# A change to a kernel

A Trainium2 kernel in raw Bass. Each change is traced through the code before it is run; then its result is given, and at the end why.

## The inputs

From the reference program:

~~~python
kernel_name = 'mk_lm_tower_d2_tok_ids768_r4_334291'
~~~

The reference program's inputs, by name, type and shape:

~~~text
x: int32 [2, 1024]
L0_tok_basin_coords: float32 [32000, 64]
L0_tok_proj_w: float32 [192, 64]
L0_tok_norm_w: float32 [192]
L0_attn_Wq: float32 [192, 12, 16]
L0_attn_bq: float32 [12, 16]
L0_attn_Wk: float32 [192, 12, 16]
L0_attn_bk: float32 [12, 16]
L0_attn_Wv: float32 [192, 12, 16]
L0_attn_bv: float32 [12, 16]
L0_attn_Wo: float32 [12, 16, 192]
L0_attn_bo: float32 [192]
L0_ffn_Ws: float32 [192, 8]
L0_ffn_bs: float32 [8]
L0_ffn_W1: float32 [8, 192, 768]
L0_ffn_b1: float32 [8, 768]
L0_ffn_W2: float32 [8, 768, 192]
L0_ffn_b2: float32 [8, 192]
L1_attn_W_in: float32 [192, 768]
L1_attn_b_in: float32 [768]
L1_attn_conv_w: float32 [384, 1, 4]
L1_attn_conv_b: float32 [384]
L1_attn_W_x: float32 [384, 32]
L1_attn_b_x: float32 [32]
L1_attn_W_dt: float32 [384, 384]
L1_attn_b_dt: float32 [384]
L1_attn_W_out: float32 [384, 192]
L1_attn_b_out: float32 [192]
L1_ffn_ln1_g: float32 [192]
L1_ffn_ln1_b: float32 [192]
L1_ffn_in_w: float32 [576, 192]
L1_ffn_in_b: float32 [576]
L1_ffn_out_w: float32 [192, 192]
L1_ffn_out_b: float32 [192]
L1_ffn_mlp_w1: float32 [192, 768]
L1_ffn_mlp_b1: float32 [768]
L1_ffn_mlp_w2: float32 [768, 192]
L1_ffn_mlp_b2: float32 [192]
L1_ffn_ln2_g: float32 [192]
L1_ffn_ln2_b: float32 [192]
L1_ffn_gate_w: float32 [4, 192]
L1_ffn_gate_b: float32 [4]
L1_ffn_exp_w1: float32 [4, 192, 768]
L1_ffn_exp_b1: float32 [4, 768]
L1_ffn_exp_w2: float32 [4, 768, 192]
L1_ffn_exp_b2: float32 [4, 192]
~~~

## The kernel

This version passes the check below. Parts that the changes do not touch are left out, as marked.

~~~python
from contextlib import ExitStack
import concourse.bass as bass
from concourse import mybir
F32 = mybir.dt.float32
BF16 = mybir.dt.bfloat16
F16 = mybir.dt.float16
I32 = mybir.dt.int32
ALU = mybir.AluOpType
ACT = mybir.ActivationFunctionType
AX = mybir.AxisListType.X
P = 128
B, S, D = 2, 1024, 192
T = B * S
DC, DH = 2, 96
G = 512
NG = T // G
NB = T // P
VOCAB, BASIN = 32000, 64
HEADS, HD = 12, 16
NH = B * HEADS
NO = 34
TERMS = 6
KA = TERMS * HD
KM = KA + 3
FF, FC = 768, 6
E0, E1 = 8, 4
TOPK = (1, 2)
R = 256
NT = [(T * k - E) // R + E for k, E in zip(TOPK, (E0, E1))]
DI, IC = 384, 3
NS = 8
C96 = {}
for _n in ("bq0", "bk0", "ln1_g", "ln1_b", "bq1", "bk1", "ln2_g", "ln2_b"):
    C96[_n] = 2 * len(C96)
N96 = 2 * len(C96)
C128 = {"b_in": 0, "conv_b": 3, "conv_w": 6, "mlp_b1": 18}
N128 = 24
ROW = {"bv0": 0, "bv1": D, "bo0": 2 * D, "bo1": 3 * D, "b_out": 4 * D, "mlp_b2": 5 * D, "norm_w": 6 * D, "bs": 7 * D, "gb": 7 * D + E0}
NROW = 7 * D + E0 + E1
RECURRING = [
    "counted", "slots_ready", "tile_experts", "xt_evac", "tile_turned", "y_evac", "y_stored0", "y_stored1", "combined",
    "b2_added", "b2_weighted", "bo_added", "cxT_ready", "cx_turned", "k_taken", "max_whole", "exp_router", "gates", "gates_rows",
    "gates_turned", "kq_0", "kq_1", "kq_2", "kq_3", "ln_done", "ln_dve", "ln_root", "ln_scaled", "ln_turned",
    "ln_var", "lo_d", "lo_p", "logits", "max_part", "max_split",  "max_turned", "mlp_added",
    "mlp_b2_added", "mlp_down", "mlp_gcol", "mlp_gelu", "mlp_up", "mlp_w0", "mlp_w1", "mlp_v0", "mlp_v1", "mrow_0", "mrow_1", "mrow_2",
    "mrow_3", "norm_done", "rc_ready", "o_evac", "o_turned", "pv_done", "qk_evac", "qk_hi", "qk_lo",
    "qk_mid", "qk_projected", "qk_rest", "qk_stored00", "qk_stored01", "qk_stored10", "qk_stored11", "router_dve", "shifted", "sk_done", "sq_done", "v_evac", "v_hi",
# ... lines 48 to 54 stand in the diff
    def __call__(self, ins):
        self.n += 1
        ins.then_inc(self.sem, 1)
        self.eng.wait_ge(self.sem, self.base + self.n)
def build(nc, A, out, stop):
    ctx = ExitStack()
    with ctx:
        def sb(name, shape, dt):
            return ctx.enter_context(nc.sbuf_tensor(name, shape, dt))
        sems = {}
        def sem(name):
            if name not in sems:
                sems[name] = ctx.enter_context(nc.semaphore(name))
            return sems[name]
        for name in RECURRING:
            sem(name)
        numbers = [sems[name].num for name in RECURRING]
        assert numbers == list(range(numbers[0], numbers[0] + len(numbers)))
        def clear(k):
            def wait(eng):
                eng.wait_ge(sem("cleared"), k)
            return dict(sp=lambda e: e.sem_clear(range(numbers[0], numbers[-1] + 1)).then_inc(sem("cleared"), 1),
                        pe=wait, act=wait, dve=wait, pool=wait)
        def dram(name, shape, dt):
            return nc.dram_tensor(name, shape, dt, kind="Internal").ap()
        ps = [ctx.enter_context(nc.psum_tensor(f"bank{i}", [P, 512], F32)) for i in range(0)]
        PS = ctx.enter_context(nc.psum_tensor("PS", [P, 8, 512], F32))
        H = sb("H", [P, NB, D], F32)
        XN = sb("XN", [DH, DC, T], F32)
        c96 = sb("c96", [DH, N96], F32)
        c128 = sb("c128", [P, N128], F32)
        rows = sb("rows", [P, NROW], F32)
        ident = sb("ident", [P, P], F32)
        zrow = sb("zrow", [P, D], F32)
        epsc = sb("epsc", [P, 2], F32)
        projT = sb("projT", [BASIN, D], F32)
        wqkv = [sb(f"wqkv{l}", [DH, DC, 3 * D], F32) for l in range(2)]
        wo = [sb(f"wo{l}", [DH, DC, D], F32) for l in range(2)]
        wr = [sb(f"wr{l}", [DH, DC, E], F32) for l, E in enumerate((E0, E1))]
        b2 = [sb(f"b2{l}", [E, D], F32) for l, E in enumerate((E0, E1))]
        join = sb("join", [P, NO], F32)
        upper = sb("upper", [P, P], F32)
        ones = sb("ones", [P, P], F32)
        smask = sb("smask", [P, 2, P], F32)
        iota = sb("iota", [P, max(NT)], F32)
        order = sb("order", [P, E0], F32)
        w_in = sb("w_in", [DH, DC, DI + NS], F32)
        w_x = sb("w_x", [P, IC, 72], F32)
        b_x = sb("b_x", [72, 1], F32)
        b_z = sb("b_z", [NS, 1], F32)
        w_out = sb("w_out", [NS, D], F32)
        ssum = sb("ssum", [P, 2, NS], F32)
        ARENA = 37700
        arena = sb("arena", [P, ARENA], F32)
        cur = [0]
        def at(shape, dt, reset=None):
            if reset is not None:
                cur[0] = reset
            n = 1
            for s in shape[1:]:
                n *= s
            words = n if dt in (F32, I32) else (n + 1) // 2
            o = cur[0]
            cur[0] += words
            assert cur[0] <= ARENA, (cur[0], ARENA)
            v = arena[0:shape[0], o:o + words]
            if dt != F32:
                v = v.bitcast(dt)
            if len(shape) > 2:
                names = "abcdef"[:len(shape) - 1]
                v = v.rearrange(f"p ({' '.join(names)}) -> p {' '.join(names)}", **{k: s for k, s in zip(names, shape[1:])})
            return v
        idx_in = at([P, NB], I32, 0)
        idx_f = at([P, NB], F32)
        idx_w = at([P, NB], F32)
        idx = at([P, NB], I32)
        emb = at([P, NB, BASIN], F32)
        embT = at([BASIN, T], F32)
        sq_e = at([P, D], F32)
        ms_e = at([P, NB], F32)
# ... lines 135 to 142 left out
        KQ = [[at([KM, S], BF16) for _ in range(4)] for _ in range(2)]
# ... lines 144 to 148 left out
        OS = at([P, 2, S], F32)
# ... lines 150 to 153 left out
        W1s = at([DH, 2, DC, FF], F32, 4096)
# ... lines 155 to 157 left out
        GC = at([P, 2, NB], F32)
# ... lines 159 to 177 left out
        XTT = at([DH, 2, DC, R], F32)
# ... lines 179 to 184 left out
        XC = at([P, IC, B, S + 3], F32, 4096)
        XV = at([P, IC, T], F32)
        XS = at([P, IC, T], F32)
# ... lines 188 to 191 left out
        REP = [at([P, S], F32) for _ in range(4)]
        UU = at([P, S], F32)
        HH = at([P, S], F32)
# ... lines 195 to 198 left out
        CXT = at([DH, DC, T], F32, mark)
        PR = at([P, 8, S], F32, mark)
        LO = at([P, 8, S], F16)
        parts = at([DH, 2, 3, DC, T], BF16, mark)
        QK = [[dram(f"{n}parts{l}", [NH, 3, HD, S], BF16) for n in "kq"] for l in range(2)]
# ... lines 204 to 208 left out
            s = sem("phase_left")
# ... lines 210 to 213 left out
        LOADS = [(c96[:, :], A["c96"]), (c128[:, :], A["c128"]), (rows[:, :], A["rows"]),
# ... lines 215 to 227 left out
        def embed_dve(v):
# ... lines 229 to 233 left out
            c(v.tensor_scalar(idx_w[:, :], idx_in[:, :], 0.0, float(VOCAB), ALU.is_lt, ALU.mult))
            c(v.tensor_tensor(idx_f[:, :], idx_in[:, :], idx_w[:, :], ALU.add))
            v.tensor_scalar(idx[:, :], idx_f[:, :], 0.0, float(VOCAB - 1), ALU.max, ALU.min).then_inc(sem("idx_ready"), 1)
            consts_loaded(v)
            for g in range(NG):
# ... lines 239 to 246 left out
            for b in range(NB):
                last = v.scalar_tensor_tensor(H[:, b, :], H[:, b, :], rr_e[:, b:b + 1], rows[:, o:o + D], ALU.mult, ALU.mult)
# ... lines 249 to 253 left out
        def embed_pe(pe):
            consts_loaded(pe)
            for g in range(NG):
# ... lines 257 to 267 left out
        def embed_act(act):
# ... lines 269 to 273 left out
            act.activation(rr_e[:, :], ms_e[:, :], ACT.Sqrt, bias=epsc[:, 1:2], scale=1.0 / D).then_inc(sem("rms_root"), 1)
        def ln_dve(v, n):
# ... lines 276 to 284 left out
            for b in range(NB):
                v.tensor_scalar(XT[:, b, :], H[:, b, :], MV[:, b, 0:1], RI[:, b:b + 1], ALU.subtract, ALU.mult)\
                 .then_inc(sem("ln_scaled"), 1)
        def ln_act(act, n, gain=None, bias=None):
            act.wait_ge(sem("ln_var"), 1)
            act.activation(RS[:, :], MV[:, :, 1], ACT.Sqrt, bias=epsc[:, 0:1]).then_inc(sem("ln_root"), 1)
            for j in range(NG * DC):
                g, k = j // DC, j % DC
                act.wait_ge(sem("ln_turned"), j + 1)
                dst, src = XN[:, k, g * G:(g + 1) * G], PS[0:DH, j, :]
                if gain is None:
                    ins = act.activation(dst, src, ACT.Copy)
                else:
                    ins = act.activation(dst, src, ACT.Identity, scale=c96[:, C96[gain] + k:C96[gain] + k + 1],
                                         bias=c96[:, C96[bias] + k:C96[bias] + k + 1])
                ins.then_inc(sem("ln_done"), 1)
        def ln_pe(pe, n):
            for j in range(NG * DC):
                g, k = j // DC, j % DC
                for q in range(4):
                    b = 4 * g + q
                    pe.wait_ge(sem("ln_scaled"), b + 1)
                    last = pe.transpose(PS[0:DH, j, q * P:(q + 1) * P], XT[:, b, k * DH:(k + 1) * DH], ident[:, :])
                last.then_inc(sem("ln_turned"), 1)
        NJ = 4 * NG
        def job(j):
            return 2 * (j // 8) + j % 2, j // 2 % 2, j // 4 % 2
        def qkv_pe(pe, l, n):
            for j in range(NJ):
                g, qk, ch = job(j)
                pe.wait_ge(sem("ln_done"), max(2 * g + 2, min(j, 3) + 1))
                if j >= 4:
                    pe.wait_ge(sem("qk_evac"), j - 3)
                col = (1 - qk) * D + ch * DH
                for k in range(DC):
# ... lines 320 to 322 left out
            for b in range(NB):
                if b >= 4:
                    pe.wait_ge(sem("v_evac"), b - 3)
                for k in range(DC):
# ... lines 327 to 329 left out
        def qkv_dve(v, l):
            for j in range(NJ + 1):
                if j < NJ:
                    g, qk, ch = job(j)
# ... lines 334 to 336 left out
                    o = C96[("bk", "bq")[qk] + str(l)] + ch
                    v.tensor_scalar(q32[:, j % 4, :], PS[0:DH, j % 4, :], c96[:, o:o + 1], (1.0, HD ** -0.5)[qk],
                                    ALU.add, ALU.mult).then_inc(sem("qk_evac"), 1)
# ... lines 340 to 344 left out
            for b in range(NB):
# ... lines 346 to 349 left out
                v.tensor_tensor(v32[:, b % 4, :], PS[:, 4 + b % 4, 0:D], rows[:, o:o + D], ALU.add).then_inc(sem("v_evac"), 1)
        def part(j, n):
            g, qk, ch = job(j)
            return parts[:, qk, n, ch, g * G:(g + 1) * G]
# ... lines 354 to 368 left out
        def qkv_pool(pool, l):
            pool.wait_ge(sem("ln_scaled"), NB)
# ... lines 371 to 387 left out
            for b in range(NB):
                last = pool.tensor_tensor(H[:, b, :], H[:, b, :], rows[:, o:o + D], ALU.add)
            last.then_inc(sem("bo_added"), 1)
        def qkv_sp(sp, l):
            for b in range(B):
                for ch in range(DC):
                    sp.wait_ge(sem("qk_lo"), 4 * (2 * b + ch + 1))
                    h0 = b * HEADS + 6 * ch
                    for qk in range(2):
                        for n in range(3):
                            sp.dma_start(QK[l][qk][h0:h0 + 6, n], parts[:, qk, n, ch, b * S:(b + 1) * S])\
                              .then_inc(sem(f"qk_stored{b}{ch}"), 16)
# ... lines 400 to 402 left out
        LO_AT = {"p": slice(0, 768), "d": slice(768, S)}
        LO_LAST = {"p": slice(0, 384), "d": slice(384, S)}
# ... lines 405 to 415 left out
        def turn_cx(pe, j):
            g, k = j // DC, j % DC
# ... lines 418 to 503 left out
        def copy_cx(act, j):
            g, k = j // DC, j % DC
# ... lines 506 to 562 left out
        def attn_dve(v, l):
# ... lines 564 to 594 left out
            def normalise(i, pair):
# ... lines 596 to 600 left out
                v.tensor_tensor(cx_at(i, pair).rearrange("p k (h d) -> p k h d", h=2), OT[:, :, 0:32].rearrange("p k (h d) -> p k h d", h=2),
                                RC[:, :, :].unsqueeze(3).broadcast_to([P, 8, 2, HD]), ALU.mult).then_inc(sem("norm_done"), 1)
# ... lines 603 to 629 left out
        def attn_sp(sp, l):
            def load(i, h):
                for qk in range(2):
# ... lines 633 to 636 left out
                    row = 0
                    for n in range(3):
                        t = 3 - n
                        a = src[n:n + 1].broadcast_to([t, HD, S]) if qk else src[0:t]
                        sp.dma_start(KQ[qk][h % 4][row:row + t * HD, :], a).then_inc(sem(f"kq_{h % 4}"), 16)
                        row += t * HD
# ... lines 643 to 664 left out
        def wo_pe(pe, l):
            pe.wait_ge(sem("norm_done"), NH // 2)
            for j in range(4, NG * DC):
                turn_cx(pe, j)
            for b in range(NB):
# ... lines 670 to 673 left out
                for k in range(DC):
                    last = pe.matmul(PS[:, CX_BANK[b % 8], 0:D], CXT[:, k, b * P:(b + 1) * P], wo[l][:, k, :], start=k == 0, stop=k == 1)
                last.then_inc(sem("wo_projected"), 1)
        def wo_act(act, l):
            for j in range(4, NG * DC):
                copy_cx(act, j)
        def wo_dve(v, l):
            v.wait_ge(sem("bo_added"), 1)
            for b in range(NB):
                v.wait_ge(sem("wo_projected"), b + 1)
                v.tensor_tensor(H[:, b, :], PS[:, CX_BANK[b % 8], 0:D], H[:, b, :], ALU.add).then_inc(sem("wo_added"), 1)
        def router_pe(pe, l, n):
            E = (E0, E1)[l]
            pe.wait_ge(sem("ln_done"), NG * DC)
            for b in range(NB):
                for k in range(DC):
# ... lines 690 to 705 left out
        def router_act(act, l):
# ... lines 707 to 711 left out
            for g in range(NG):
# ... lines 713 to 715 left out
        def router_dve(v, l):
# ... lines 717 to 723 left out
            def largest(m, out_sel):
                c(v.tensor_reduce(m, lg, AX, ALU.max))
                c(v.tensor_tensor(out_sel, lg, wide(m), ALU.is_equal))
                c(v.tensor_tensor(out_sel, out_sel, rank, ALU.mult))
# ... lines 728 to 731 left out
            c(v.tensor_tensor(lg, PS[:, 0, 0:NB * E].rearrange("p (b e) -> p b e", e=E),
                              rows[:, o:o + E].unsqueeze(1).broadcast_to([P, NB, E]), ALU.add))
# ... lines 734 to 736 left out
            else:
                c(v.scalar_tensor_tensor(lg, sel[:, 0], -3.0e38, lg, ALU.mult, ALU.add))
# ... lines 739 to 746 left out
            c(v.tensor_tensor_scan(INC[:, :], smask[:, l, :], CNT[:, :], 0.0, ALU.mult, ALU.add))
            c(v.tensor_scalar(TI[:, te], inc[:, :, KB - 1], float(R - 1), None, ALU.add))
            c(v.tensor_scalar(TI[:, te], TI[:, te], 8, None, ALU.logical_shift_right))
            c(v.tensor_copy(TF[:, te], TI[:, te]))
            c(v.tensor_tensor_scan(TINC[:, te], ones[:, te], TF[:, te], 0.0, ALU.mult, ALU.add))
            c(v.tensor_tensor(TB[:, te], TINC[:, te], TF[:, te], ALU.subtract))
            c(v.tensor_scalar(TB[:, te], TB[:, te], float(R), None, ALU.mult))
            c(v.tensor_tensor(inc, inc, cnt, ALU.subtract))
            c(v.tensor_tensor(inc, inc, TB[:, te].unsqueeze(2).broadcast_to([P, E, KB]), ALU.add))
            c(v.tensor_tensor(pos, PS[:, 1, 0:P].rearrange(eb, e=E), inc, ALU.add))
            c(v.tensor_tensor(pos, pos, SELF[:, :].rearrange(eb, e=E), ALU.mult))
            c(v.tensor_reduce(SLF[:, 0:KB], POS[:, :].rearrange("p (e b) -> p b e", e=E), AX, ALU.add))
# ... lines 759 to 762 left out
            c(v.tensor_reduce(TEF[:, 0:nt], GE[:, 0:nt, te], AX, ALU.add))
            v.tensor_scalar(TE[:, 0:nt], TEF[:, 0:nt], float(E - 1), None, ALU.min).then_inc(sem("tile_experts"), 1)
            v.wait_ge(sem("exp_router"), 1)
            if l == 0:
                c(v.tensor_reduce(t2[:, :], ex, AX, ALU.add))
                c(v.reciprocal(GK[:, 0, :], t2[:, :]))
                v.tensor_tensor(gt, sel[:, 0], wide(GK[:, 0, :]), ALU.mult).then_inc(sem("gates"), 1)
            else:
                c(v.tensor_scalar(t1[:, :], t2[:, :], 1.0, None, ALU.add))
                c(v.reciprocal(GK[:, 0, :], t1[:, :]))
                c(v.tensor_tensor(GK[:, 1, :], t2[:, :], GK[:, 0, :], ALU.mult))
                c(v.tensor_tensor(ex, sel[:, 1], wide(GK[:, 1, :]), ALU.mult))
                c(v.tensor_tensor(l2, sel[:, 0], wide(GK[:, 0, :]), ALU.mult))
                v.tensor_tensor(gt, ex, l2, ALU.add).then_inc(sem("gates"), 1)
            for b in range(NB):
                v.wait_ge(sem("b2_weighted"), b + 1)
                v.tensor_tensor(H[:, b, :], PS[:, 5 + b % 3, 0:D], H[:, b, :], ALU.add).then_inc(sem("b2_added"), 1)
# ... lines 780 to 844 left out
        def moe_pe(pe, l):
            def turn(i, x):
# ... lines 847 to 850 left out
                for k in range(DC):
# ... lines 852 to 854 left out
            def up(i, x):
# ... lines 856 to 858 left out
                for f in range(FC):
# ... lines 860 to 862 left out
                    for k in range(DC):
# ... lines 864 to 875 left out
            pe.wait_ge(sem("gates_rows"), NG)
# ... lines 877 to 887 left out
        def moe_act(act, l, gain=None, bias=None):
            def evac(i, x):
# ... lines 890 to 893 left out
                dst, src = XTT[:, s, :, :], PS[0:DH, s, :].rearrange("p (k n) -> p k n", k=DC)
                if gain is None:
                    ins = act.activation(dst, src, ACT.Copy)
                else:
                    for k in range(DC):
                        ins = act.activation(dst[:, k, :], src[:, k, :], ACT.Identity, scale=c96[:, C96[gain] + k:C96[gain] + k + 1],
                                             bias=c96[:, C96[bias] + k:C96[bias] + k + 1])
                ins.then_inc(sem("xt_evac"), 1)
            def gelu(i, x):
# ... lines 903 to 905 left out
                for f in range(FC):
                    act.wait_ge(sem("mlp_up"), 12 * i + 6 * x + f + 1)
                    act.activation(HT[:, s, f, 0:R], PS[:, 2 + (6 * x + f) % 4, 0:R], ACT.Gelu, bias=B1s[:, s, f:f + 1])\
# ... lines 909 to 933 left out
        def combine_dve(v, l):
            for n in range(TOPK[l] * NB):
# ... lines 936 to 939 left out
                v.scalar_tensor_tensor(H[:, b, :], YGT[:, n, :], GK[:, k, b:b + 1], H[:, b, :], ALU.mult, ALU.add).then_inc(sem("combined"), 1)
# ... lines 941 to 954 left out
                sp.dma_start(W1s[:, s, :, :].rearrange("p k n -> p (k n)"), of(w1)).then_inc(sem(f"mlp_w{s}"), 16)
                sp.dma_start(W2s[:, s, :, :].rearrange("p k n -> p (k n)"), of(w2)).then_inc(sem(f"mlp_w{s}"), 16)
                sp.dma_start(B1s[:, s, :], of(bb1)).then_inc(sem(f"mlp_w{s}"), 16)
            for e in range(min(E, 2)):
                load(0, e)
            if E > 2:
                def body(i):
                    for e in range(2):
                        sp.wait_ge(sem("mlp_down"), 32 * i + 16 * (e + 1))
                        load(i, e + 2)
                if E > 4:
                    with sp.Fori(0, E // 2 - 1) as i:
                        body(i)
                else:
                    body(0)
        def mlp_pe(pe, nm, E):
            def up(i, m):
                s, g = m // 4 % 2, m % 4
                if g == 0:
                    pe.wait_ge(sem(f"mlp_w{s}"), 48 * i + 48 * (m // 8 + 1))
                for f in range(FC):
                    n = 6 * m + f
                    if not (isinstance(i, int) and 48 * i + n < 4):
                        pe.wait_ge(sem("mlp_gelu"), 48 * i + n - 3)
                    for k in range(DC):
                        last = pe.matmul(PS[:, n % 4, :], W1s[:, s, k, f * P:(f + 1) * P], XN[:, k, g * G:(g + 1) * G],
                                         start=k == 0, stop=k == 1)
                    last.then_inc(sem("mlp_up"), 1)
            def down(i, m):
                s, g = m // 4 % 2, m % 4
                pe.wait_ge(sem("mlp_gelu"), 48 * i + 6 * (m + 1))
                for q in range(4):
                    n = 4 * m + q
                    if not (isinstance(i, int) and 32 * i + n < 4):
                        pe.wait_ge(sem("mlp_added"), 32 * i + n - 3)
                    for f in range(FC):
                        last = pe.matmul(PS[:, 4 + q, 0:D], HT[:, m % 2, f, q * P:(q + 1) * P], W2s[:, s, f, :],
                                         start=f == 0, stop=f == FC - 1)
                    last.then_inc(sem("mlp_down"), 1)
            up(0, 0)
            def body(i, n, lastb):
                for m in range(n):
                    if not (lastb and m == n - 1):
                        up(i, m + 1)
                    down(i, m)
            mlp_steps(pe, E, body)
        def mlp_act(act, nm, E):
            def body(i, n, lastb):
                for m in range(n):
                    s = m // 4 % 2
                    if not (isinstance(i, int) and 8 * i + m < 2):
                        act.wait_ge(sem("mlp_down"), 32 * i + 4 * (m - 1))
                    for f in range(FC):
                        act.wait_ge(sem("mlp_up"), 48 * i + 6 * m + f + 1)
                        act.activation(HT[:, m % 2, f, :], PS[:, (6 * m + f) % 4, :], ACT.Gelu, bias=B1s[:, s, f:f + 1])\
                           .then_inc(sem("mlp_gelu"), 1)
            mlp_steps(act, E, body)
        def mlp_dve(v, nm, E):
            def body(i, n, lastb):
                for m in range(n):
                    e, g = m // 4, m % 4
                    if g == 0 and E > 1:
                        if not (isinstance(i, int) and 2 * i + e < 2):
                            v.wait_ge(sem("mlp_added"), 32 * i + 16 * e - 16)
                        if isinstance(i, int):
                            src = GT[:, :, 2 * i + e:2 * i + e + 1]
                        else:
                            src = GT[:, :, bass.ds(2 * i + e, 1)]
                        v.tensor_copy(GC[:, e % 2, :].unsqueeze(2), src).then_inc(sem("mlp_gcol"), 1)
                        v.wait_ge(sem("mlp_gcol"), 2 * i + e + 1)
                    for q in range(4):
                        b = 4 * g + q
                        v.wait_ge(sem("mlp_down"), 32 * i + 4 * m + q + 1)
                        if not (isinstance(i, int) and 2 * i + e == 0):
                            v.wait_ge(sem("mlp_added"), 32 * i + 4 * m + q - 15)
                        if E > 1:
                            ins = v.scalar_tensor_tensor(H[:, b, :], PS[:, 4 + q, 0:D], GC[:, e % 2, b:b + 1], H[:, b, :], ALU.mult, ALU.add)
                        else:
                            ins = v.tensor_tensor(H[:, b, :], PS[:, 4 + q, 0:D], H[:, b, :], ALU.add)
                        ins.then_inc(sem("mlp_added"), 1)
# ... lines 1035 to 1042 stand in the diff
        def mamba_pe(pe):
            n = 0
# ... lines 1045 to 1050 stand in the diff
                        last = pe.matmul(PS[0:M, n % 4, :], w_in[:, k, c * P:c * P + M], XN[:, k, g * G:(g + 1) * G],
                                         start=k == 0, stop=k == 1)
                    last.then_inc(sem("xz_projected"), 1)
                    n += 1
            for g in range(NG):
                pe.wait_ge(sem("silu_done"), 3 * B if g >= 2 else 3)
                for k in range(IC):
                    last = pe.matmul(PS[0:72, 4 + g, :], w_x[:, k, :], XS[:, k, g * G:(g + 1) * G], start=k == 0, stop=k == IC - 1)
                last.then_inc(sem("dbc_projected"), 1)
            pe.wait_ge(sem("weighted_states"), 1)
            for g in range(NG):
                pe.matmul(PS[0:NS, g, :], ssum[:, g // 2, :], UU[:, g % 2 * G:(g % 2 + 1) * G], start=True, stop=True)\
                  .then_inc(sem("ys_summed"), 1)
            for b in range(NB):
                pe.wait_ge(sem("ys_gated"), b // 4 + 1)
                if b >= 4:
                    pe.wait_ge(sem("mamba_added"), b - 3)
                pe.matmul(PS[:, 4 + b % 4, 0:D], YG[:, b * P:(b + 1) * P], w_out[:, :], start=True, stop=True)\
                  .then_inc(sem("mamba_projected"), 1)
        def mamba_act(act):
            n = 0
            act.wait_ge(sem("pads_zeroed"), 1)
            for g in range(NG):
                b, o = g // 2, g % 2 * G
                for c in range(IC + 1):
                    act.wait_ge(sem("xz_projected"), n + 1)
                    if c < IC:
                        ins = act.activation(XC[:, c, b, 3 + o:3 + o + G], PS[:, n % 4, :], ACT.Identity,
                                             bias=c128[:, C128["b_in"] + c:C128["b_in"] + c + 1])
                    else:
# ... lines 1081 to 1086 stand in the diff
                    act.activation(XS[:, c, b * S:(b + 1) * S], XV[:, c, b * S:(b + 1) * S], ACT.Silu).then_inc(sem("silu_done"), 1)
            act.activation(ZS[:, :], ZT[:, :], ACT.Silu).then_inc(sem("z_silu"), 1)
            act.wait_ge(sem("dbc_evac"), NG)
            act.activation(RT[0:NS, :], RT[0:NS, :], ACT.Sigmoid, scale=-1.0).then_inc(sem("decay_ready"), 1)
        def mamba_sp(sp):
            sp.wait_ge(sem("silu_done"), 4)
            for b in range(B):
                sp.dma_start(SCAN[3, b], XS[0:NS, 0, b * S:(b + 1) * S]).then_inc(sem("scan_stored"), 16)
            sp.wait_ge(sem("decay_ready"), 1)
            for q in range(3):
                for b in range(B):
                    sp.dma_start(SCAN[q, b], RT[32 * q:32 * q + NS, b * S:(b + 1) * S]).then_inc(sem("scan_stored"), 16)
            sp.wait_ge(sem("scan_stored"), 16 * 8)
            for q in range(4):
                for b in range(B):
                    src = SCAN[q, b]
                    if q < 3:
                        src = src.unsqueeze(0).broadcast_to([NS, NS, S])
# ... lines 1105 to 1124 stand in the diff
                            c(ins)
            for g in range(NG):
                v.wait_ge(sem("dbc_projected"), g + 1)
                v.tensor_scalar(RT[:, g * G:(g + 1) * G], PS[0:72, 4 + g, :], b_x[:, 0:1], None, ALU.add).then_inc(sem("dbc_evac"), 1)
            v.wait_ge(sem("scan_loaded"), 16 * 8)
            c(v.tensor_tensor(UU[:, :], REP[1][:, :], REP[3][:, :], ALU.mult))
            c(v.tensor_tensor_scan(HH[:, :], REP[0][:, :], UU[:, :], 0.0, ALU.mult, ALU.add))
            v.tensor_tensor(UU[:, :], HH[:, :], REP[2][:, :], ALU.mult).then_inc(sem("weighted_states"), 1)
            v.wait_ge(sem("z_silu"), 1)
            for g in range(NG):
                v.wait_ge(sem("ys_summed"), g + 1)
                v.tensor_tensor(YG[:, g * G:(g + 1) * G], PS[0:NS, g, :], ZS[:, g * G:(g + 1) * G], ALU.mult).then_inc(sem("ys_gated"), 1)
            v.wait_ge(sem("b_out_added"), 1)
            for b in range(NB):
                v.wait_ge(sem("mamba_projected"), b + 1)
                v.tensor_tensor(H[:, b, :], PS[:, 4 + b % 4, 0:D], H[:, b, :], ALU.add).then_inc(sem("mamba_added"), 1)
        def store_sp(sp):
            sp.wait_ge(sem("phase_left"), 5 * nphase[0])
            sp.dma_start(out.rearrange("(b p) d -> p b d", p=P), H[:, :, :]).then_inc(sem("stored"), 16)
            sp.wait_ge(sem("stored"), 16)
        def plan(name, eng, st):
            k = 0
            for n, ph in enumerate(PHASES):
                if name in ph:
                    ph[name](eng)
                if n < len(PHASES) - 1 and n in NOBAR:
                    eng.drain()
                else:
                    k += 1
# ... lines 1154 to 1160 stand in the diff
        def norm_dve(v):
            c = Chain(v, sem("norm_in_place"))
            for b in range(NB):
                last = v.bn_stats(ST[:, b, :], H[:, b, :])
            c(last)
            for b in range(NB):
                last = v.bn_aggr(MV[:, b, :], ST[:, b, :])
            last.then_inc(sem("norm_var"), 1)
            v.wait_ge(sem("norm_root"), 1)
            c(v.reciprocal(RI[:, :], RS[:, :]))
            v.wait_ge(sem("h_kept"), 16)
            for b in range(NB):
                v.tensor_scalar(H[:, b, :], H[:, b, :], MV[:, b, 0:1], RI[:, b:b + 1], ALU.subtract, ALU.mult)
        def norm_act(act):
            act.wait_ge(sem("norm_var"), 1)
            act.activation(RS[:, :], MV[:, :, 1], ACT.Sqrt, bias=epsc[:, 0:1]).then_inc(sem("norm_root"), 1)
        def last_sp(sp):
            sp.dma_start(HK[:, :, :].rearrange("p b d -> p (b d)"), H_KEPT).then_inc(sem("h_back"), 16)
        def last_dve(v):
            v.wait_ge(sem("h_back"), 16)
            v.tensor_tensor(H[:, :, :], H[:, :, :], HK[:, :, :], ALU.add)
        def turn_pe(pe):
            for j in range(NG * DC):
                g, k = j // DC, j % DC
                for q in range(4):
                    b = 4 * g + q
                    last = pe.transpose(PS[0:DH, j, q * P:(q + 1) * P], H[:, b, k * DH:(k + 1) * DH], ident[:, :])
                last.then_inc(sem("x_turned"), 1)
        def turn_act(act):
            for j in range(NG * DC):
                g, k = j // DC, j % DC
                act.wait_ge(sem("x_turned"), j + 1)
                act.activation(XN[:, k, g * G:(g + 1) * G], PS[0:DH, j, :], ACT.Copy)
        def ln(n, gain=None, bias=None):
            return dict(pe=lambda e: ln_pe(e, n), act=lambda e: ln_act(e, n, gain, bias), dve=lambda e: ln_dve(e, n))
        def router(l, n):
            return dict(pe=lambda e: router_pe(e, l, n), act=lambda e: router_act(e, l), dve=lambda e: router_dve(e, l),
                        pool=lambda e: router_pool(e, l))
        def experts(l, nm, gain=None, bias=None):
            return [dict(pe=lambda e: moe_pe(e, l), act=lambda e: moe_act(e, l, gain, bias), dve=lambda e: moe_dve(e, l),
                         pool=lambda e: moe_pool(e, l), sp=lambda e: moe_sp(e, l, [A[f"{nm}_{k}"] for k in ("w1", "w2", "b1")])),
                    dict(pool=lambda e: combine_pool(e, l), dve=lambda e: combine_dve(e, l))]
        def attention(l, n=0, gain=None, bias=None):
            return [
                ln(n, gain, bias),
                dict(pe=lambda e: qkv_pe(e, l, n), act=lambda e: qkv_act(e, l), dve=lambda e: qkv_dve(e, l),
                     pool=lambda e: qkv_pool(e, l), sp=lambda e: qkv_sp(e, l)),
                dict(pe=lambda e: attn_pe(e, l), act=lambda e: attn_act(e, l), dve=lambda e: attn_dve(e, l),
                     pool=lambda e: attn_pool(e, l), sp=lambda e: attn_sp(e, l)),
                dict(pe=lambda e: wo_pe(e, l), act=lambda e: wo_act(e, l), dve=lambda e: wo_dve(e, l)),
            ]
        PHASES = [
            dict(sp=embed_sp, dve=embed_dve, pool=embed_pool, pe=embed_pe, act=embed_act),
            *attention(0),
# ... lines 1215 to 1225 stand in the diff
            dict(sp=last_sp, dve=last_dve),
        ][:stop]
        @block.sync
        def _(sp):
            plan("sp", sp, None)
            store_sp(sp)
        @block.gpsimd
        def _(pool):
            plan("pool", pool, None)
        @block.scalar
        def _(act):
            plan("act", act, None)
        @block.tensor
        def _(pe):
            plan("pe", pe, None)
        @block.vector
        def _(v):
            plan("dve", v, None)
def kernel(**inputs):
    import numpy as np
    import concourse.bacc as bacc
    from concourse.bass_utils import run_bass_kernel_spmd as run
    w = {k: np.asarray(v) for k, v in inputs.items()}
    def chunk(a, n):
        return np.ascontiguousarray(a.reshape(-1, n, a.shape[-1]).transpose(1, 0, 2))
    def col(a, n):
        return a.reshape(-1, n).T
    v96 = {"bq0": w["L0_attn_bq"], "bk0": w["L0_attn_bk"], "ln1_g": w["L1_ffn_ln1_g"], "ln1_b": w["L1_ffn_ln1_b"],
           "bq1": w["L1_ffn_in_b"][0:D], "bk1": w["L1_ffn_in_b"][D:2 * D], "ln2_g": w["L1_ffn_ln2_g"], "ln2_b": w["L1_ffn_ln2_b"]}
    v128 = [w["L1_attn_b_in"][0:DI], w["L1_attn_conv_b"], np.ascontiguousarray(w["L1_attn_conv_w"][:, 0, :].T), w["L1_ffn_mlp_b1"]]
    row = np.concatenate([w["L0_attn_bv"].reshape(-1), w["L1_ffn_in_b"][2 * D:], w["L0_attn_bo"], w["L1_ffn_out_b"],
                          w["L1_attn_b_out"], w["L1_ffn_mlp_b2"], w["L0_tok_norm_w"], w["L0_ffn_bs"], w["L1_ffn_gate_b"]])
    arrays = {
        "x": np.ascontiguousarray(w["x"].reshape(NB, P).T),
        "coords": w["L0_tok_basin_coords"],
        "c96": np.ascontiguousarray(np.concatenate([col(v96[k], DH) for k in C96], 1)),
        "c128": np.ascontiguousarray(np.concatenate([col(v, P) for v in v128], 1)),
        "rows": np.ascontiguousarray(np.broadcast_to(row, (P, NROW))),
        "ident": np.eye(P, dtype=np.float32),
        "projT": np.ascontiguousarray(w["L0_tok_proj_w"].T),
        "wqkv0": chunk(np.concatenate([w[f"L0_attn_W{n}"].reshape(D, D) for n in "qkv"], 1), DH),
        "wo0": chunk(w["L0_attn_Wo"].reshape(D, D), DH),
        "wqkv1": chunk(np.ascontiguousarray(w["L1_ffn_in_w"].T), DH),
        "wo1": chunk(np.ascontiguousarray(w["L1_ffn_out_w"].T), DH),
    }
    def experts(nm, w1, b1, w2):
        E = w1.shape[0]
        arrays[f"{nm}_w1"] = np.ascontiguousarray(w1.reshape(E, DC, DH, FF).transpose(0, 2, 1, 3).reshape(E, DH, DC * FF))
        arrays[f"{nm}_w2"] = np.ascontiguousarray(w2.reshape(E, FC, P, D).transpose(0, 2, 1, 3).reshape(E, P, FC * D))
        arrays[f"{nm}_b1"] = np.ascontiguousarray(b1.reshape(E, FC, P).transpose(0, 2, 1))
    experts("moe0", w["L0_ffn_W1"], w["L0_ffn_b1"], w["L0_ffn_W2"])
    experts("moe1", w["L1_ffn_exp_w1"], w["L1_ffn_exp_b1"], w["L1_ffn_exp_w2"])
    experts("mlp", w["L1_ffn_mlp_w1"][None], w["L1_ffn_mlp_b1"][None], w["L1_ffn_mlp_w2"][None])
    arrays["wr0"] = chunk(w["L0_ffn_Ws"], DH)
    arrays["wr1"] = chunk(np.ascontiguousarray(w["L1_ffn_gate_w"].T), DH)
    arrays["b20"] = w["L0_ffn_b2"]
    arrays["b21"] = w["L1_ffn_exp_b2"]
    join = np.zeros((P, NO), np.float32)
    for n in range(32):
        join[n, n] = join[32 + n, n] = 1.0
    join[64, 32] = join[80, 33] = 1.0
    arrays["join"] = join
    arrays["upper"] = np.triu(np.ones((P, P), np.float32), 1)
    arrays["ones"] = np.ones((P, P), np.float32)
    smask = np.ones((P, 2, P), np.float32)
    for l, E in enumerate((E0, E1)):
        smask[:, l, ::P // E] = 0.0
    arrays["smask"] = smask
    arrays["iota"] = np.ascontiguousarray(np.broadcast_to(np.arange(max(NT), dtype=np.float32), (P, max(NT))))
    arrays["order"] = np.ascontiguousarray(np.broadcast_to(np.arange(E0, 0, -1, dtype=np.float32), (P, E0)))
    arrays["w_in"] = chunk(w["L1_attn_W_in"][:, 0:DI + NS], DH)
    w_x = np.zeros((DI, 72), np.float32)
    b_x = np.zeros((72, 1), np.float32)
    w_x[:, 0:NS] = w["L1_attn_W_dt"][:, 0:NS]
    b_x[0:NS, 0] = w["L1_attn_b_dt"][0:NS]
    for q in range(2):
        w_x[:, 32 * (q + 1):32 * (q + 1) + NS] = w["L1_attn_W_x"][:, (2 + q) * NS:(3 + q) * NS]
        b_x[32 * (q + 1):32 * (q + 1) + NS, 0] = w["L1_attn_b_x"][(2 + q) * NS:(3 + q) * NS]
    arrays["w_x"] = chunk(w_x, P)
    arrays["b_x"] = b_x
# ... lines 1306 to 1317 left out
    return y.reshape(B, S, D)
~~~

## The check

Each version is built for the chip and then run in the instruction-level simulator with its race detector on. The run must end, and the outputs must be finite and agree with the reference within bounds. A version can fail by a data race, a semaphore race, a deadlock, NaN or inf, wrong values, a read of memory that it has not written, or a refusal by the build. The simulator fills memory that was never written with NaN and refuses most reads of bytes that still belong to an earlier tile.

## Change 1, to the kernel above

~~~diff
--- before.py
+++ after.py
@@ -48,7 +48,7 @@
     "v_lo", "v_projected", "vs_ready", "vs_zeroed", "wo_added", "wo_projected",
 ]
 STOP=None
-NOBAR = {0,1,2,3,14,15,16,17,6}
+NOBAR = {0,1,2,3,14,15,16,17,6,7,8,11}
 class Chain:
     def __init__(self, eng, sem, base=0):
         self.eng, self.sem, self.base, self.n = eng, sem, base, 0
@@ -1035,8 +1035,9 @@
             if E == 1:
                 v.wait_ge(sem("mlp_b2_added"), 1)
             mlp_steps(v, E, body)
-        def add_row(pool, row, name):
+        def add_row(pool, row, name, read, count):
             o = ROW[row]
+            pool.wait_ge(sem(read), count)
             pool.tensor_tensor(H[:, :, :], H[:, :, :], rows[:, o:o + D].unsqueeze(1).broadcast_to([P, NB, D]), ALU.add)\
                 .then_inc(sem(name), 1)
         SCAN = dram("scan_rows", [4, B, NS, S], F32)
@@ -1045,6 +1046,7 @@
             for g in range(NG):
                 for c in range(IC + 1):
                     M = P if c < IC else NS
+                    pe.wait_ge(sem("ln_done"), max(2 * g + 2, min(n, 3) + 1))
                     if n >= 4:
                         pe.wait_ge(sem("xz_evac"), n - 3)
                     for k in range(DC):
@@ -1081,6 +1083,11 @@
                         ins = act.activation(ZT[:, g * G:(g + 1) * G], PS[0:NS, n % 4, :], ACT.Identity, bias=b_z[:, 0:1])
                     ins.then_inc(sem("xz_evac"), 1)
                     n += 1
+                if g % 2:
+                    act.wait_ge(sem("xz_evac"), n)
+                    for c in range(IC):
+                        act.activation(XV[:, c, b * S:(b + 1) * S], XC[:, c, b, 0:S], ACT.Identity, scale=conv_w(0, c),
+                                       bias=c128[:, C128["conv_b"] + c:C128["conv_b"] + c + 1]).then_inc(sem("first_tap"), 1)
             for b in range(B):
                 for c in range(IC):
                     act.wait_ge(sem("conv_done"), 3 * b + c + 1)
@@ -1105,20 +1112,18 @@
                     else:
                         src = src.unsqueeze(1).broadcast_to([NS, NS, S])
                     sp.dma_start(REP[q][b * 64:(b + 1) * 64, :], src).then_inc(sem("scan_loaded"), 16)
+        def conv_w(j, ch):
+            return c128[:, C128["conv_w"] + 3 * j + ch:C128["conv_w"] + 3 * j + ch + 1]
         def mamba_dve(v):
             v.memset(XC[:, :, :, 0:3], 0.0).then_inc(sem("pads_zeroed"), 1)
             c = Chain(v, sem("mamba_dve"))
-            w = lambda j, ch: c128[:, C128["conv_w"] + 3 * j + ch:C128["conv_w"] + 3 * j + ch + 1]
             for b in range(B):
                 v.wait_ge(sem("xz_evac"), 8 * (b + 1))
-                for j in range(4):
+                v.wait_ge(sem("first_tap"), IC * (b + 1))
+                for j in range(1, 4):
                     for ch in range(IC):
                         o, x = XV[:, ch, b * S:(b + 1) * S], XC[:, ch, b, j:j + S]
-                        if j == 0:
-                            cb = C128["conv_b"] + ch
-                            ins = v.tensor_scalar(o, x, w(j, ch), c128[:, cb:cb + 1], ALU.mult, ALU.add)
-                        else:
-                            ins = v.scalar_tensor_tensor(o, x, w(j, ch), o, ALU.mult, ALU.add)
+                        ins = v.scalar_tensor_tensor(o, x, conv_w(j, ch), o, ALU.mult, ALU.add)
                         if j == 3:
                             ins.then_inc(sem("conv_done"), 1)
                         elif ch == IC - 1:
@@ -1154,7 +1159,7 @@
                     barrier(eng, k)
             nphase[0] = k
         H_KEPT = dram("h_kept", [P, NB * D], F32)
-        HK = at([P, NB, D], F32, 20000)
+        HK = at([P, NB, D], F32, 4096)
         def keep_sp(sp):
             sp.dma_start(H_KEPT, H[:, :, :].rearrange("p b d -> p (b d)")).then_inc(sem("h_kept"), 16)
             sp.wait_ge(sem("h_kept"), 16)
@@ -1215,11 +1220,11 @@
             clear(1), ln(1), router(0, 1),
             *experts(0, "moe0"),
             clear(2), ln(2),
-            dict(pe=mamba_pe, act=mamba_act, sp=mamba_sp, dve=mamba_dve, pool=lambda e: add_row(e, "b_out", "b_out_added")),
+            dict(pe=mamba_pe, act=mamba_act, sp=mamba_sp, dve=mamba_dve, pool=lambda e: add_row(e, "b_out", "b_out_added", "ln_scaled", NB)),
             clear(3), dict(sp=keep_sp, dve=norm_dve, act=norm_act), *attention(1, 3, "ln1_g", "ln1_b"),
             clear(4), dict(pe=turn_pe, act=turn_act),
             dict(pe=lambda e: mlp_pe(e, "mlp", 1), act=lambda e: mlp_act(e, "mlp", 1), dve=lambda e: mlp_dve(e, "mlp", 1),
-                 pool=lambda e: add_row(e, "mlp_b2", "mlp_b2_added"),
+                 pool=lambda e: add_row(e, "mlp_b2", "mlp_b2_added", "x_turned", NG * DC),
                  sp=lambda e: mlp_sp(e, "mlp", 1, [A[f"mlp_{k}"] for k in ("w1", "w2", "b1")])),
             clear(5), ln(4, "ln2_g", "ln2_b"), router(1, 4),
             *experts(1, "moe1", "ln2_g", "ln2_b"),
~~~

### Trace

**Step 1. Hunks in order.**
- `NOBAR` gains 7, 8, 11: after those phases each engine drains itself and meets no all-engine barrier.
- `add_row` gains `read, count` and a Pool wait before it rewrites `H`.
- `mamba_pe` gains a wait on `ln_done` before each xz group (banks 0-3, source `XN`).
- `mamba_act` computes conv tap 0 into `XV` from `XC`, incrementing a new `first_tap`.
- `conv_w` replaces the lambda `w`.
- `mamba_dve` loses tap 0 and waits on `first_tap`.
- `HK` moves from word 20000 to 4096.
- The two `add_row` calls pass `"ln_scaled", NB` and `"x_turned", NG * DC`.

**Step 2. Which boundaries open.** Counting `PHASES`: 0 embed, 1-4 attention, 5 clear(1), 6 ln(1), 7 router, 8 moe, 9 combine, 10 clear(2), 11 ln(2), 12 mamba, 13 clear(3), 14 norm, 15-18 attention, 19 clear(4), 20 turn, 21 mlp, 22 clear(5), 23 ln, 24 router, 25 moe, 26 combine, 27 last. The new gaps are router to moe, moe to combine (both only for l=0) and ln(2) to mamba. The barriers after 5, 9, 10, 12, 20 and 26 remain. `nphase[0] = k` still counts real barriers, so `5 * nphase[0]` follows automatically.

**Step 3. PE in ln(2) to mamba: XN and PSUM.** `ln_act` reads bank j and writes chunk j, then increments `ln_done`, j = 0..7. For n=0, g=0 the wait is max(2,1)=2: both chunks of `XN` for g=0 are written and banks 0 and 1 are read. n=1 waits for 2, n=2 for 3, n=3 for 4, so each of banks 0-3 has been evacuated before its first overwrite. n=4 (g=1) waits for max(4,4)=4, which covers j=2,3, plus `xz_evac` 1 for bank 0. n=8 waits for 6. n=15 waits for 8 and `xz_evac` 12. The `dbc` matmuls in banks 4-7 come later on PE, after the wait for 8, hence after every LN read. The transposes of the same banks are earlier PE writes, and the page on TensorE states that matmuls complete in program order. No bank conflict is left here.

**Step 4. Does `ln_done` start from zero?** It is listed in `RECURRING`; clear(2) is phase 10 and is followed by a barrier. Only ln(2) increments it before phase 13. The value 8 is reachable without anything in mamba: PE finishes its transposes first, then ACT its eight copies. No cycle.

**Step 5. Pool against H.** Does `add_row` overwrite `H` while `ln_dve` reads it? The wait is `ln_scaled` >= 16, and each of the 16 increments hangs on the `tensor_scalar` that reads `H[:, b, :]`. Statistics feed those instructions through `MV` and `RI`, so they are older. `ln_scaled` is recurring and reset in phase 10. `mamba_dve` adds to `H` only after `b_out_added`. For the MLP, `x_turned` reaches 8 from `turn_pe`, and each increment follows the last transpose reading `H` in its group; the barrier after 20 stands too. Both callers pass the new arguments.

**Step 6. Early writes into the arena.** `memset(XC[:, :, :, 0:3])` can now run while PE still reads `XT`. `XC` starts at word 4096, `XV` at 4096+6162=10258, `XS` at 16402. Does `XT` lie below 4096? Its definition is among lines left out. `XT` is 16*192=3072 words, and `W1s` and `XC` both start at 4096, which fits an LN area below that. The printed lines show no overlap; this remains an unseen dependence.

**Step 7. Tap 0 on ACT.** At g=1, n is 8 after the inner loop; ACT waits for `xz_evac` 8, so its own eight writes have landed. It reads `XC[:, c, 0, 0:1024]`; columns 0-2 are zeroed under `pads_zeroed`, columns 3-1023 come from g=0 and g=1. At g=3 n is 16 and b=1. The result is `conv_w(0,c) * x + conv_b`, the same as the removed `tensor_scalar`. Scale and bias are [128,1] fp32 SBUF operands, legal for ACTIVATE. `conv_w` is defined before any phase lambda executes, and `c`, `b` are current.

**Step 8. DVE after tap 0.** For b=0 it waits for `xz_evac` 8 and `first_tap` 3; for b=1, 16 and 6. ACT alone increments `first_tap` in order, so 3 can only mean b=0 is written. j=1 reads and writes `XV`, the chain step at ch=2 separates taps, and j=3 still increments `conv_done`. The chain now takes two steps per b instead of three; `Chain` counts its own `n`, and no other wait holds that total. `first_tap` is absent from `RECURRING`, but mamba occurs once, and lazy creation leaves the asserted numbering untouched.

**Step 9. Hang in mamba?** PE at n=8 needs `xz_evac` 5, and ACT has given 8 before its tap instructions. ACT's wait for 8 is met by itself. DVE needs ACT's tap instructions, which need from DVE only the memset issued first. No cycle.

**Step 10. Router to moe, l=0.** `router_dve` ends by reading banks 5-7 for b=13,14,15 (6, 7, 5). `moe_pe` later writes banks 2-5 in `up`. Can `up` f=3 strike bank 5 during the last addition? `moe_pe` prints `pe.wait_ge(sem("gates_rows"), NG)`, which would be superfluous under a barrier, so waits of this sort are already there; a wait on `b2_added` would be in lines 848-887, left out. The weight loads need expert numbers from `tile_experts`, incremented late in the router, though the waiting lines are unseen. Neither a race nor its absence follows from print.

**Step 11. Moe to combine.** `combine_dve` modifies `H` after `router_dve`'s `b2_added` on the same engine, with a drain between; it consumes `YGT` from a Pool gather. The gather must follow `y_stored0/1`; that wait is left out, as is the place of `YGT` beside live moe buffers. The barrier after 9 still guards everything following.

**Step 12. HK at 4096.** It covers words 4096-7167. Its load starts after the barrier following phase 26, and `last_dve` waits `h_back` 16 and uses only `H` and `HK`. Nothing else is live there.

**Step 13. Weighing.** Every printed new access is ordered with exact counts. The riskiest printed one is xz matmul n into bank n%4, closed by `max(2 * g + 2, min(n, 3) + 1)`. The residual danger is a data race at the unseen router/moe edge, bank 5 or an aliased buffer. The forecast is a pass.

Verdict before the run: it passes the check (chance of passing: 73 in 100).

### Result

The version passed the check.

## Why change 1 passed

A near version failed with a data race:

~~~text
RaceCondition: Single-core race (core 0)
WRITE(H) without proper synchronization with prior op READ(H) which is DVE instruction #1039, but this WRITE is only synchronized with DVE instructions through #1038.
Prior Instruction I-11363 : DVE BNStats wait:S[phase_left]>=20 out=[dt.float32@arena_set+3072:[[37700, 128], [1, 6]]] in=[dt.float32@H_set:[[3072, 128], [1, 192]]] 
Current Instruction I-1697 :  PL TensorTensor out=[dt.float32@H_set:[[3072, 128], [1, 3072]]] in=[dt.float32@H_set:[[3072, 128], [1, 3072]], dt.float32@rows_set+768:[[1356, 128], [0, 16], [1, 192]]] op=AluOpType.add  update:S[b_out_added]++1
~~~

From that version to this one (the hunks that bear on the fault; 4 others are left out):

~~~diff
--- before.py
+++ after.py
@@ -1036,6 +1036,7 @@
                 v.wait_ge(sem("mlp_b2_added"), 1)
             mlp_steps(v, E, body)
-        def add_row(pool, row, name):
+        def add_row(pool, row, name, read, count):
             o = ROW[row]
+            pool.wait_ge(sem(read), count)
             pool.tensor_tensor(H[:, :, :], H[:, :, :], rows[:, o:o + D].unsqueeze(1).broadcast_to([P, NB, D]), ALU.add)\
                 .then_inc(sem(name), 1)
@@ -1216,9 +1221,9 @@
             *experts(0, "moe0"),
             clear(2), ln(2),
-            dict(pe=mamba_pe, act=mamba_act, sp=mamba_sp, dve=mamba_dve, pool=lambda e: add_row(e, "b_out", "b_out_added")),
+            dict(pe=mamba_pe, act=mamba_act, sp=mamba_sp, dve=mamba_dve, pool=lambda e: add_row(e, "b_out", "b_out_added", "ln_scaled", NB)),
             clear(3), dict(sp=keep_sp, dve=norm_dve, act=norm_act), *attention(1, 3, "ln1_g", "ln1_b"),
             clear(4), dict(pe=turn_pe, act=turn_act),
             dict(pe=lambda e: mlp_pe(e, "mlp", 1), act=lambda e: mlp_act(e, "mlp", 1), dve=lambda e: mlp_dve(e, "mlp", 1),
-                 pool=lambda e: add_row(e, "mlp_b2", "mlp_b2_added"),
+                 pool=lambda e: add_row(e, "mlp_b2", "mlp_b2_added", "x_turned", NG * DC),
                  sp=lambda e: mlp_sp(e, "mlp", 1, [A[f"mlp_{k}"] for k in ("w1", "w2", "b1")])),
             clear(5), ln(4, "ln2_g", "ln2_b"), router(1, 4),
~~~

The easiest break is Pool's in-place bias add on `H`. With 11 in `NOBAR`, the barrier between ln(2) and the mamba phase is gone, and Pool has no work in ln(2). Pool can therefore reach `add_row` while `ln_dve` is still reading `H`.

The near version shows this. Its `PL TensorTensor` writes all 3072 words per partition of `H` and updates `b_out_added`, but is ordered with DVE only through #1038. DVE #1039, the prior instruction, is a BNStats reading `H` after `phase_left>=20`. That is four real barriers of five engines (after phases 4, 5, 9 and 10), which places it in ln(2).

The passing version has `pool.wait_ge(sem(read), count)` with `"ln_scaled", NB`. Each of the 16 increments sits on a `tensor_scalar` that reads `H[:, b, :]` and takes `MV` and `RI`, which derive from the statistics. Count 16 therefore covers both kinds of read. clear(2) resets the semaphore, and the kept barrier after it prevents a stale count. In the kernel before the change, the barrier after phase 11 gave this order.

The deciding rule comes from the message, that a write must be synchronized with the earlier read. It agrees with the Trainium skill's overview, where engines run independently unless a semaphore joins them. A chip run was not run.

The trace in hindsight. The forecast was right. Step 5 decided it: `ln_scaled` >= 16 covers every `H` read by `ln_dve`. Recounted: phases 0 to 27, four barriers before ln(2), 16 increments. 

Steps 6, 10 and 11 rested on left-out lines. For step 6, the message prints the BNStats output at `arena_set+3072`, which fits the 3072-word `XT` guess, likely with statistics right after it and below 4096. The pass settles, for this checker only, the doubts on the router-to-moe and moe-to-combine edges: no race was reported on bank 5 or on the gather. Which unseen lines order them stays unknown.

To carry over. When an all-engine barrier is removed, check each engine that was idle in the earlier phase: its first write to a shared buffer needs a wait that covers the last reads, such as one on a count attached to them, and if that semaphore was used before, a stale count must not meet the wait (here `ln_scaled` was reset behind a kept barrier).
